# A change to a kernel

A Trainium2 kernel in raw Bass. Each change is traced through the code before it is run; then its result is given, and at the end why.

## The inputs

From the reference program:

~~~python
kernel_name = 'mk_prb_d1_jaxref_r4_2dd148'
~~~

The reference program's inputs, by name, type and shape:

~~~text
L0_attn_x: float32 [4, 1024, 256]
L0_attn_Wq: float32 [256, 256]
L0_attn_bq: float32 [256]
L0_attn_Wk: float32 [256, 256]
L0_attn_bk: float32 [256]
L0_attn_Wv: float32 [256, 256]
L0_attn_bv: float32 [256]
L0_attn_Wo: float32 [256, 256]
L0_attn_bo: float32 [256]
L0_ffn_router_w: float32 [16, 256]
L0_ffn_router_b: float32 [16]
L0_ffn_w1: float32 [1024, 256]
L0_ffn_b1: float32 [1024]
L0_ffn_w2: float32 [256, 1024]
L0_ffn_b2: float32 [256]
~~~

## The kernel

This version passes the check below. Parts that the changes do not touch are left out, as marked.

~~~python
from contextlib import ExitStack
import numpy as np
import concourse.bass as bass
from concourse import mybir
F32 = mybir.dt.float32
BF16 = mybir.dt.bfloat16
I32 = mybir.dt.int32
ALU = mybir.AluOpType
ACT = mybir.ActivationFunctionType
AX = mybir.AxisListType
P = 128
B, T, D = 4, 1024, 256
H, HD = 16, 16
F, NBLK, TOPK = 1024, 16, 4
NT = T // P
KB = D // P
FB = F // P
GH = 4
NG = H // GH
GROUPS = B * NG
HALF = 512
QTR = 256
VW = HD + 1
OW = 32
NTERM = 6
NPIECE = 3
KROWS = NTERM * HD
SROWS = KROWS + NPIECE
Q_PIECE = (0, 1, 2, 0, 1, 0)
K_PIECE = (0, 0, 0, 1, 1, 2)
BIG = 1e30
LOWEST = -3e38
EPS = 1e-5
SCALE = 1.0 / float(HD) ** 0.5
RSQRT_MAGIC = float(0x5F3759DF)
NEWTON = 4
LN_STEPS = 2 * NT + 3 + 3 * NEWTON
UNITS = [(c, j) for c in range(2) for j in range(NT) if j * P < (c + 1) * HALF]
NU = len(UNITS)
MAXU = [(3, 0, 512), (2, 0, 384), (1, 0, 256), (0, 0, 128), (4, 0, 512), (5, 0, 512), (6, 0, 512), (7, 0, 512),
        (7, 1, 512), (6, 1, 384), (5, 1, 256), (4, 1, 128)]
HALF_OF = [i // 4 for i, c, w in MAXU]
S_SLOTS, M_SLOTS, P_SLOTS, STACKS = 3, 3, 4, 3
RUN = 3
STACK_INC = 16 * 2
PIECES_INC = 16 * 2 * NTERM
def chain(b, r):
    return b * 4 + r - 1
def diagonal(c, j):
    return j * P >= c * HALF
def hid(b, q, *blocks):
    return [("hid", b, q, m) for m in blocks]
def ffn(b, *tiles):
    return [("ffn", b, t) for t in tiles]
def proj(b, *halves):
    return [("proj", b, r, c) for r, c in halves]
def xnT_of(b, *pairs):
    return [("xnT", b, u) for u in pairs]
def values_of(b, *tiles):
    return [("v", b, t) for t in tiles]
def out_of(b, *pairs):
    return [("out", b, u) for u in pairs]
def yT_of(b):
    return [("yT", b, u) for u in range(4)]
COST = {"hid": 2 * 4 * QTR + QTR, "ffn": FB * 4 * D, "proj": KB * 4 * HALF, "v": KB * 4 * (D + NBLK),
        "xnT": 4 * 2 * P, "unselT": NT * P, "yT": 4 * 2 * P, "out": 4 * 4 * D, "oT": 4 * 2 * P, "maxT": P}
ON_S = ("xnT", "proj", "v", "hid", "yT")
FIRST = (xnT_of(0, 0, 1, 2, 3) + proj(0, (0, 0), (0, 1), (1, 0), (1, 1)) + values_of(0, *range(NT))
         + proj(0, (2, 0), (2, 1), (3, 0), (3, 1)) + [("unselT", 0)] + hid(0, 0, *range(FB)))
def after(k, works):
    return [(k, what) for what in works]
def turns(n):
    at = {(1, 1): [("maxT", n, 1)], (8, 1): [("oT", n, 0)]}
    if n:
        at[2, 1] = [("oT", n - 1, 1)]
    if n + 1 < GROUPS:
        at[8, 0] = [("maxT", n + 1, 0)]
    return at
def group_work(b, g):
    more = b + 1 < B
    w = []
    if g == 0:
        if b:
            w += after(0, [("unselT", b)] + hid(b, 0, 0, 1, 2)) + after(4, yT_of(b - 1))
            w += after(5, out_of(b - 1, 0, 1) + hid(b, 0, 3) + out_of(b - 1, 2, 3) + hid(b, 0, 4, 5, 6, 7))
        else:
            w += after(0, ffn(b, 3) + hid(b, 2, *range(FB)) + ffn(b, 4))
        if more:
            w += after(8 if b else 9, xnT_of(b + 1, 0, 1, 2, 3) + proj(b + 1, (0, 0), (0, 1)))
    elif g == 1:
        if more:
            w += after(0, proj(b + 1, (1, 0)))
        if b:
            w += after(2, ffn(b, 0))
        if more:
            w += after(3, proj(b + 1, (1, 1)))
        if b:
            w += after(4, ffn(b, 1) + hid(b, 1, *range(FB)) + ffn(b, 2))
        else:
            w += after(4, ffn(b, 5) + hid(b, 3, 0, 1, 2, 3, 4, 5))
        if more:
            w += after(9, proj(b + 1, (2, 0)))
    elif g == 2:
        if more:
            w += after(0, proj(b + 1, (2, 1)))
        if b:
            w += after(1, ffn(b, 3) + hid(b, 2, 0, 1))
        else:
            w += after(1, hid(b, 3, 6, 7))
        if more:
            w += after(4, proj(b + 1, (3, 0))) + after(5, proj(b + 1, (3, 1)))
        if b:
            w += after(6, hid(b, 2, 2, 3, 4, 5, 6, 7) + ffn(b, 4, 5))
        else:
            w += after(7, ffn(b, 6))
    else:
        if more:
            w += after(0, values_of(b + 1, *range(NT)))
        if b:
            w += after(0, hid(b, 3, *range(FB)) + ffn(b, 6, 7))
        else:
            w += after(6, ffn(b, 7))
    return w
def width(k):
    c, j = UNITS[k]
    return (c + 1) * HALF - max(c * HALF, j * P)
def pv_units(n, k):
    u = n * NU + k
    return range(u - RUN, u) if u and u % RUN == 0 else range(0)
def paced(works, at, fixed):
    read = [w + P for i, c, w in MAXU]
    total = sum(COST[what[0]] for _, what in works) + sum(fixed)
    done, gone = 0, 0
    for k in range(NU):
        for h in range(GH):
            gone += read[k]
            done += fixed[k * GH + h]
            last = k == NU - 1 and h == GH - 1
            at.setdefault((k, h), [])
            while works and (last or works[0][0] <= k and done + COST[works[0][1][0]] / 2
                             <= total * gone / (GH * sum(read))):
                at[k, h].append(works[0][1])
                done += COST[works.pop(0)[1][0]]
    return at
def group_fixed(n):
    columns = []
    for k in range(NU):
        for h in range(GH):
            columns += [2 * width(k) + (P if diagonal(*UNITS[k]) else 0)]
        columns[-1] += sum(4 * width(u % NU) for u in pv_units(n, k))
    return columns
FIRST_MAX = paced(after(0, ffn(0, 0, 1) + hid(0, 1, *range(FB)) + ffn(0, 2)),
                  {(8, 0): [("maxT", 0, 0)]}, [w for i, c, w in MAXU for _ in range(GH)])
WORK = [paced(group_work(n // NG, n % NG), turns(n), group_fixed(n)) for n in range(GROUPS)]
NORMALISED = {0: 1, 3: 2, 7: 3}
TURNED = {}
for _n in range(GROUPS):
    for (_k, _h), _works in WORK[_n].items():
        for _what in _works:
            if _what[0] == "proj" and _what[3] == 1:
                _at = (_n * NU + _k) * GH + _h + 3
                TURNED[_at // GH // NU, _at // GH % NU, _at % GH] = _what[1:3]
LAST = ([("oT", GROUPS - 1, 1)] + yT_of(B - 1) + out_of(B - 1, 0, 1, 2, 3))
S_ORDER = [what for what in FIRST if what[0] in ON_S]
M_ORDER = [what for what in FIRST if what[0] not in ON_S]
for _k in range(NU):
    for _h in range(GH):
        M_ORDER += [("max", 0, _k * GH + _h)]
        S_ORDER += [what for what in FIRST_MAX[_k, _h] if what[0] in ON_S]
        M_ORDER += [what for what in FIRST_MAX[_k, _h] if what[0] not in ON_S]
for _n in range(GROUPS):
    for _k in range(NU):
        for _h in range(GH):
            S_ORDER += [("score", _n, _k, _h)]
            if _n + 1 < GROUPS:
                M_ORDER += [("max", _n + 1, _k * GH + _h)]
            S_ORDER += [what for what in WORK[_n][_k, _h] if what[0] in ON_S]
            M_ORDER += [what for what in WORK[_n][_k, _h] if what[0] not in ON_S]
S_ORDER += [what for what in LAST if what[0] in ON_S]
M_ORDER += [what for what in LAST if what[0] not in ON_S]
S_COUNT = {what: n + 1 for n, what in enumerate(S_ORDER)}
M_COUNT = {what: n + 1 for n, what in enumerate(M_ORDER)}
class Ring:
    def __init__(self, order, slots):
        self.order, self.slots, self.n = order, slots, 0
    def take(self, *what):
        assert self.order[self.n] == what, (self.order[self.n], what)
        self.n += 1
        return (self.n - 1) % self.slots, self.n - 1
    def end(self):
        assert self.n == len(self.order)
def block_kernel(nc, x, wqT, bq, wkT, bk, wvT, bv, woT, bo, rwT, rb, w1T, b1, w2T, b2,
                 cos_c, sin_c, ident_c, identb_c, tri_c, sel_c, term_scratch, max_scratch, out):
    with ExitStack() as ctx:
        def sb(name, shape, dt=F32):
            return ctx.enter_context(nc.sbuf_tensor(name, shape, dt))
        def sem(name):
            return ctx.enter_context(nc.semaphore(name))
        s_bank = ctx.enter_context(nc.psum_tensor("s_bank", [P, S_SLOTS, HALF], F32))
        m_bank = ctx.enter_context(nc.psum_tensor("m_bank", [P, M_SLOTS, HALF], F32))
        o_bank = ctx.enter_context(nc.psum_tensor("o_bank", [P, 2, HALF], F32))
        x_sb = sb("x_sb", [P, NT, D])
        xnT = sb("xnT", [P, 2, KB, T])
# ... lines 204 to 229 left out
        yT = rope_sb[:, 0]
        oT = sb("oT", [P, HALF])
# ... lines 232 to 234 left out
        unselT = sb("unselT", [P, T], BF16)
# ... lines 236 to 259 left out
        wqk_in, wv_in, w1_in, w2_in, wo_in = (sem(n) for n in ("wqk_in", "wv_in", "w1_in", "w2_in", "wo_in"))
# ... lines 261 to 263 left out
        pad_set = sem("pad_set")
# ... lines 265 to 269 left out
        m_fill = sem("m_fill")
        m_out = sem("m_out")
# ... lines 272 to 274 left out
        turned = sem("turned")
# ... lines 276 to 293 left out
        def rope_pair(r):
            return rope_sb[:, r % 2, 0, :], rope_sb[:, r % 2, 1, :]
# ... lines 296 to 321 left out
            def load_acc(b, h):
                if b:
                    sp.wait_ge(stored[h], b * 16)
                t = slice(h * NT // 2, (h + 1) * NT // 2)
                sp.dma_start(acc[:, t, :], x_rows[b][:, t, :]).then_inc(acc_in[h], 16)
            def load_x(b):
                sp.wait_ge(s_out, S_COUNT["xnT", b - 1, NT // 2 - 1])
                sp.dma_start(x_sb[:], x_rows[b]).then_inc(x_in, 16)
            def store_out(b, h):
                sp.wait_ge(m_out, M_COUNT["out", b, 2 * h + 1])
                t = slice(h * NT // 2, (h + 1) * NT // 2)
                sp.dma_start(out_rows[b, :, t, :], acc[:, t, :]).then_inc(stored[h], 16)
# ... lines 334 to 412 left out
            def turn(b, r):
                y, y2 = rope_pair(r)
                pool.wait_ge(turned, chain(b, r))
                nc.gpsimd.tensor_tensor(y2, y2, sin_sb[:], ALU.mult).then_inc(rotated, 1)
                nc.gpsimd.tensor_tensor(y, y, cos_sb[:], ALU.mult).then_inc(rotated, 1)
            def low_piece(b, r):
                pool.wait_ge(mid_done, chain(b, r))
                _, y2 = rope_pair(r)
                nc.gpsimd.tensor_tensor(pieces[:, r % 2, 2, :], y2, pieces[:, r % 2, 1, :],
                                        ALU.subtract).then_inc(low_done, 1)
# ... lines 423 to 439 left out
            def normalise_x(b):
                pool.wait_ge(ln_step, (b + 1) * LN_STEPS)
                for t in range(NT):
                    nc.gpsimd.tensor_scalar(x_sb[:, t, :], x_sb[:, t, :], mv[:, t, 0:1], rstd[:, t:t + 1],
                                            ALU.subtract, ALU.mult).then_inc(xn_ready, 1)
# ... lines 445 to 463 left out
            def add_biases(b, h):
                t = slice(h * NT // 2, (h + 1) * NT // 2)
                pool.wait_ge(acc_in[h], b * 16 + 16)
                nc.gpsimd.tensor_tensor(acc[:, t, :], acc[:, t, :], bo_sb[:, None, :].broadcast_to([P, NT // 2, D]),
                                        ALU.add).then_inc(acc_ready[h], 1)
# ... lines 469 to 511 left out
        def _(act):
            ring = Ring(S_ORDER, S_SLOTS)
            def filled(*what):
                slot, n = ring.take(*what)
                act.wait_ge(s_fill, n + 1)
                return s_bank[:, slot, :]
            def first_high_piece(r, c):
                half = slice(c * HALF, (c + 1) * HALF)
                y, _ = rope_pair(r)
                act.wait_ge(first_rope, 2 * r + c + 1)
                nc.scalar.activation(pieces[:, r, 0, half], y[:, half], ACT.Copy).then_inc(first_high, 1)
            def first_mid_piece(r, c):
                half = slice(c * HALF, (c + 1) * HALF)
                _, y2 = rope_pair(r)
                act.wait_ge(first_rest, 2 * r + c + 1)
                nc.scalar.activation(pieces[:, r, 1, half], y2[:, half], ACT.Copy).then_inc(first_mid, 1)
            def take_xnT(b, u):
                t = slice(2 * u * P, 2 * (u + 1) * P)
                bank = filled("xnT", b, u)
                nc.scalar.activation(xnT[:, b % 2, :, t], bank.rearrange("p (k n) -> p k n", k=KB),
                                     ACT.Copy).then_inc(s_out, 1)
# ... lines 533 to 543 left out
            def take_v(b, t):
                bank = filled("v", b, t)
                nc.scalar.activation(v_sb[:, b % 2, t, :, 0:HD], bank[:, 0:D].rearrange("p (h d) -> p h d", h=H),
                                     ACT.Copy)
                nc.scalar.activation(raw_logits[:, t, :], bank[:, D:D + NBLK], ACT.Copy).then_inc(s_out, 1)
            def hidden(b, q, m):
                if m == 0 and (b or q):
                    act.wait_ge(m_fill, M_COUNT[("ffn", b, 2 * q - 1) if q else ("ffn", b - 1, NT - 1)])
                nc.scalar.activation(hT[:, m, :], filled("hid", b, q, m)[:, 0:QTR], ACT.Relu,
                                     bias=b1_sb[:, m:m + 1]).then_inc(s_out, 1)
            def take_yT(b, u):
                kb, h = u // 2, u % 2
                if b and u == 0:
                    act.wait_ge(m_fill, M_COUNT["out", b - 1, 3])
                if u == 0:
                    act.wait_ge(low_done, chain(min(b + 1, B - 1), 2))
                nc.scalar.activation(yT[:, kb, h * HALF:(h + 1) * HALF], filled("yT", b, u), ACT.Identity,
                                     bias=bv_sb[:, kb:kb + 1]).then_inc(s_out, 1)
            def take_o(n, c):
                act.wait_ge(pv_done, n * NU + (2 * RUN if c == 0 else NU))
                if n or c:
                    act.wait_ge(m_fill, M_COUNT[("oT", n, 0) if c else ("oT", n - 1, 1)])
                nc.scalar.activation(oT[:], o_bank[:, c, :], ACT.Copy).then_inc(o_out, 1)
            def exp(n, k, h):
                c, j = UNITS[k]
                w = (c + 1) * HALF - max(c * HALF, j * P)
                u = n * NU + k
                if h == 0 and u >= P_SLOTS:
                    act.wait_ge(pv_done, u - P_SLOTS + 1)
                nc.scalar.activation(probs[:, u % P_SLOTS, h, 0:w], filled("score", n, k, h)[:, 0:w], ACT.Exp,
                                     scale=SCALE).then_inc(s_out, 1)
            def take(what):
                if what[0] == "xnT":
                    take_xnT(*what[1:])
                elif what[0] == "proj":
                    take_projection(*what[1:])
                elif what[0] == "v":
                    take_v(*what[1:])
                elif what[0] == "hid":
                    hidden(*what[1:])
                elif what[0] == "yT":
                    take_yT(*what[1:])
# ... lines 586 to 593 left out
                    first_high_piece(0, 0)
                if what == ("proj", 0, 1, 0):
                    first_high_piece(0, 1)
                if what == ("v", 0, 0):
                    first_mid_piece(0, 0)
                if what == ("v", 0, 2):
                    first_high_piece(1, 0)
                if what == ("v", 0, 3):
                    first_mid_piece(0, 1)
                if what == ("v", 0, 5):
                    first_high_piece(1, 1)
                if what == ("v", 0, 6):
                    first_mid_piece(1, 0)
                if what == ("v", 0, 7):
                    first_mid_piece(1, 1)
            for k in range(NU):
                for h in range(GH):
                    for what in FIRST_MAX[k, h]:
                        take(what)
            for n in range(GROUPS):
                for k in range(NU):
                    for h in range(GH):
                        exp(n, k, h)
                        for what in WORK[n][k, h]:
                            take(what)
                        if n and (k, h) == (1, 0):
                            take_o(n - 1, 1)
                        if (k, h) == (7, 0):
                            take_o(n, 0)
            take_o(GROUPS - 1, 1)
            for what in LAST:
                take(what)
            ring.end()
        @block.tensor
        def _(pe):
            sring, mring = Ring(S_ORDER, S_SLOTS), Ring(M_ORDER, M_SLOTS)
            def s_free(*what):
                slot, n = sring.take(*what)
                if n >= S_SLOTS:
                    pe.wait_ge(s_out, n - S_SLOTS + 1)
                return s_bank[:, slot, :]
            def m_free(*what):
                slot, n = mring.take(*what)
                if n >= M_SLOTS:
                    pe.wait_ge(m_out, n - M_SLOTS + 1)
                return m_bank[:, slot, :]
            def turn_x(b, u):
                pe.wait_ge(xn_ready, b * NT + 2 * u + 2)
                bank = s_free("xnT", b, u)
                for k in range(KB):
                    for i in range(2):
                        at = (2 * k + i) * P
                        last = nc.tensor.transpose(bank[:, at:at + P], x_sb[:, 2 * u + i, k * P:(k + 1) * P], ident[:])
                last.then_inc(s_fill, 1)
            def project(b, r, c):
                mb, w = r // 2, (wq_sb, wk_sb)[r % 2]
                if r == 0:
                    pe.wait_ge(s_out, S_COUNT["xnT", b, NT // 2 - 1])
                bank = s_free("proj", b, r, c)
                for k in range(KB):
                    last = nc.tensor.matmul(bank, w[:, k, mb * P:(mb + 1) * P],
                                            xnT[:, b % 2, k, c * HALF:(c + 1) * HALF],
                                            start=(k == 0), stop=(k == KB - 1))
                last.then_inc(s_fill, 1)
            def values(b, t):
                bank = s_free("v", b, t)
                for k in range(KB):
                    last = nc.tensor.matmul(bank[:, 0:D + NBLK], xnT[:, b % 2, k, t * P:(t + 1) * P], wv_sb[:, k, :],
                                            start=(k == 0), stop=(k == KB - 1))
                last.then_inc(s_fill, 1)
            def turn_unselected(b):
                pe.wait_ge(unsel_ready, b + 1)
                bank = m_free("unselT", b)
                for t in range(NT):
                    last = nc.tensor.transpose(bank.bitcast(BF16)[0:NBLK, t * P:(t + 1) * P], unsel[:, t, :], identb[:])
                last.then_inc(m_fill, 1)
            def hidden(b, q, m):
                bank = s_free("hid", b, q, m)
                tokens = slice(q * QTR, (q + 1) * QTR)
                for k in range(KB):
                    nc.tensor.matmul(bank[:, 0:QTR], w1_sb[:, k, m * P:(m + 1) * P], xnT[:, b % 2, k, tokens],
                                     start=(k == 0), stop=False)
                if q == 0 and m == 0:
                    pe.wait_ge(m_out, M_COUNT["unselT", b])
                nc.tensor.matmul(bank[:, 0:QTR], sel[:, m, :], unselT[:, tokens], start=False,
                                 stop=True).then_inc(s_fill, 1)
            def ffn_tile(b, t):
                bank = m_free("ffn", b, t)
                for m in range(FB):
                    if t % 2 == 0:
                        pe.wait_ge(s_out, S_COUNT["hid", b, t // 2, m])
                    last = nc.tensor.matmul(bank[:, 0:D], hT[:, m, t % 2 * P:(t % 2 + 1) * P], w2_sb[:, m, :],
                                            start=(m == 0), stop=(m == FB - 1))
                last.then_inc(m_fill, 1)
            def max_unit(n, k, h):
                at = n % STACKS
                if k == 0 and h == 0:
                    pe.wait_ge(stacked[at], (n // STACKS + 1) * STACK_INC)
                i, c, w = MAXU[k]
                bank = m_free("max", n, k * GH + h)
                nc.tensor.matmul(bank[:, 0:w], q_st[0:KROWS, at, h, i * P:(i + 1) * P],
                                 k_st[0:KROWS, at, h, c * HALF:c * HALF + w], start=True, stop=True).then_inc(m_fill, 1)
            def turn_maxima(n, half):
                pe.wait_ge(max_pcs, 2 * n + half + 1)
                bank = m_free("maxT", n, half)
                nc.tensor.transpose(bank.bitcast(BF16)[0:NPIECE * GH * 4, 0:P],
                                    max_pc[:, half].rearrange("p k r -> p (k r)"), identb[:]).then_inc(m_fill, 1)
            def turn_o(n, c):
                pe.wait_ge(o_out, 2 * n + c + 1)
                bank = m_free("oT", n, c)
                for t in range(4):
                    last = nc.tensor.transpose(bank[:, t * P:(t + 1) * P], oT[:, t * P:(t + 1) * P], ident[:])
                last.then_inc(m_fill, 1)
            def turn_y(b, u):
                kb, h = u // 2, u % 2
                if u == 0:
                    pe.wait_ge(m_out, M_COUNT["oT", b * NG + NG - 1, 1])
                bank = s_free("yT", b, u)
                for t in range(4):
                    last = nc.tensor.transpose(bank[:, t * P:(t + 1) * P], y_sb[:, 4 * h + t, kb * P:(kb + 1) * P],
                                               ident[:])
                last.then_inc(s_fill, 1)
            def out_tiles(b, u):
                if u == 0:
                    pe.wait_ge(s_out, S_COUNT["yT", b, 3])
                bank = m_free("out", b, u)
                for i in range(2):
                    t = 2 * u + i
                    for k in range(KB):
                        last = nc.tensor.matmul(bank[:, i * D:(i + 1) * D], yT[:, k, t * P:(t + 1) * P],
                                                wo_sb[:, k, :], start=(k == 0), stop=(k == KB - 1))
                last.then_inc(m_fill, 1)
            def score(n, k, h):
                c, j = UNITS[k]
                at = n % STACKS
                q0 = max(c * HALF, j * P)
                w = (c + 1) * HALF - q0
                if j == 0 and h == 0:
                    pe.wait_ge(max_rows[c], (n + 1) * 16)
                bank = s_free("score", n, k, h)
                last = nc.tensor.matmul(bank[:, 0:w], k_st[0:SROWS, at, h, j * P:(j + 1) * P],
                                        q_st[0:SROWS, at, h, q0:q0 + w], start=True, stop=not diagonal(c, j))
                if diagonal(c, j):
                    last = nc.tensor.matmul(bank[:, 0:P], tri_k, identb[:], start=False, stop=True)
                last.then_inc(s_fill, 1)
            def pv(u):
                n, k = u // NU, u % NU
                b, g = n // NG, n % NG
                c, j = UNITS[k]
                q0 = max(c * HALF, j * P) - c * HALF
                pe.wait_ge(s_out, S_COUNT["score", n, k, GH - 1])
                if j == 0 and n:
                    pe.wait_ge(o_out, 2 * n - 1 + c)
                for h in range(GH):
                    last = nc.tensor.matmul(o_bank[h * OW:h * OW + VW, c, q0:HALF], v_sb[:, b % 2, j, g * GH + h, :],
                                            probs[:, u % P_SLOTS, h, 0:HALF - q0], start=(j == 0),
                                            stop=(j == 4 * c + 3), tile_position=(0, h * OW))
                last.then_inc(pv_done, 1)
            def work(what):
                if what[0] == "xnT":
                    turn_x(*what[1:])
                elif what[0] == "proj":
                    project(*what[1:])
                elif what[0] == "v":
                    values(*what[1:])
                elif what[0] == "unselT":
                    turn_unselected(*what[1:])
                elif what[0] == "hid":
                    hidden(*what[1:])
                elif what[0] == "ffn":
                    ffn_tile(*what[1:])
                elif what[0] == "maxT":
                    turn_maxima(*what[1:])
                elif what[0] == "oT":
                    turn_o(*what[1:])
                elif what[0] == "yT":
                    turn_y(*what[1:])
                elif what[0] == "out":
                    out_tiles(*what[1:])
            pe.wait_ge(ident_in, 16)
            for what in FIRST:
                if what == ("proj", 0, 0, 0):
                    pe.wait_ge(wqk_in, 32)
                if what == ("v", 0, 0):
                    pe.wait_ge(wv_in, 32)
                if what == ("unselT", 0):
                    pe.wait_ge(mask_in, 48)
                if what == ("hid", 0, 0, 0):
                    pe.wait_ge(w1_in, 16)
                work(what)
            pe.wait_ge(wo_in, 16)
            pe.wait_ge(ones_set, 3)
            for k in range(NU):
                for h in range(GH):
                    max_unit(0, k, h)
                    for what in FIRST_MAX[k, h]:
                        if what == ("ffn", 0, 0):
                            pe.wait_ge(w2_in, 16)
                        work(what)
            pe.wait_ge(pad_set, 4)
            for n in range(GROUPS):
                for k in range(NU):
                    for h in range(GH):
                        score(n, k, h)
                        if n + 1 < GROUPS:
                            max_unit(n + 1, k, h)
                        if h == GH - 1:
                            for u in pv_units(n, k):
                                pv(u)
                        for what in WORK[n][k, h]:
                            work(what)
            for u in pv_units(GROUPS, 0):
                pv(u)
            for what in LAST:
                work(what)
            sring.end()
            mring.end()
        @block.vector
        def _(dve):
            ring = Ring(M_ORDER, M_SLOTS)
            ln_steps = [0]
            steps = [0]
            def filled(*what):
                slot, n = ring.take(*what)
                dve.wait_ge(m_fill, n + 1)
                return m_bank[:, slot, :]
            def link(ins):
                steps[0] += 1
                ins.then_inc(dve_step, 1)
                dve.wait_ge(dve_step, steps[0])
            def ln_link(ins):
                ln_steps[0] += 1
                ins.then_inc(ln_step, 1)
                dve.wait_ge(ln_step, ln_steps[0])
            def ln_stats(b, *tiles):
                for t in tiles:
                    if b == 0 and t == 0:
# ... lines 831 to 835 left out
            def ln_variance():
                dve.wait_ge(ln_step, ln_steps[0])
                for t in range(NT):
                    ln_steps[0] += 1
                    nc.vector.bn_aggr(mv[:, t, :], stats[:, t, :]).then_inc(ln_step, 1)
                dve.wait_ge(ln_step, ln_steps[0])
                ln_link(nc.vector.tensor_scalar(var[:], mv[:, :, 1], EPS, None, ALU.add))
            def ln_guess():
                ln_link(nc.vector.tensor_scalar(guess[:], var[:].bitcast(I32), 1, None, ALU.logical_shift_right))
                ln_link(nc.vector.tensor_scalar(rstd[:].bitcast(I32), guess[:], -1.0, RSQRT_MAGIC, ALU.mult, ALU.add))
            def ln_newton():
                ln_link(nc.vector.tensor_tensor(square[:], rstd[:], rstd[:], ALU.mult))
                ln_link(nc.vector.scalar_tensor_tensor(square[:], square[:], -0.5, var[:], ALU.mult, ALU.mult))
                ln_link(nc.vector.scalar_tensor_tensor(rstd[:], square[:], 1.5, rstd[:], ALU.add, ALU.mult))
            def ln_factors():
                ln_variance()
                ln_guess()
                for _ in range(NEWTON):
                    ln_newton()
            def ln_part(b, k, h):
                if k < 2:
                    ln_stats(b, 4 * k + h)
                elif (k, h) == (2, 0):
                    ln_variance()
                elif (k, h) == (2, 2):
                    ln_guess()
                elif 3 <= k < 3 + NEWTON and h == 1:
                    ln_newton()
            def ln_apply(*tiles):
                for t in tiles:
                    nc.vector.tensor_scalar(x_sb[:, t, :], x_sb[:, t, :], mv[:, t, 0:1], rstd[:, t:t + 1],
                                            ALU.subtract, ALU.mult).then_inc(xn_ready, 1)
            def turn_halves(b, r):
                y, y2 = rope_pair(r)
                if b:
                    dve.wait_ge(low_done, chain(b, r - 2))
                dve.wait_ge(s_out, S_COUNT["proj", b, r, 1])
                nc.vector.stream_shuffle(y2, y, [p ^ (HD // 2) for p in range(32)]).then_inc(turned, 1)
            def first_rotation(r, c):
                half = slice(c * HALF, (c + 1) * HALF)
                y, y2 = (x[:, half] for x in rope_pair(r))
                dve.wait_ge(s_out, S_COUNT["proj", 0, r, c])
                link(nc.vector.stream_shuffle(y2, y, [p ^ (HD // 2) for p in range(32)]))
                nc.vector.tensor_tensor(y2, y2, sin_sb[:, half], ALU.mult)
                link(nc.vector.tensor_tensor(y, y, cos_sb[:, half], ALU.mult))
                nc.vector.tensor_tensor(y, y, y2, ALU.add).then_inc(first_rope, 1)
            def first_remainder(r, c):
                half = slice(c * HALF, (c + 1) * HALF)
                y, y2 = (x[:, half] for x in rope_pair(r))
                dve.wait_ge(first_high, 2 * r + c + 1)
                nc.vector.tensor_tensor(y2, y, pieces[:, r, 0, half], ALU.subtract).then_inc(first_rest, 1)
            def first_low_piece(r, c):
                half = slice(c * HALF, (c + 1) * HALF)
                _, y2 = rope_pair(r)
                dve.wait_ge(first_mid, 2 * r + c + 1)
                nc.vector.tensor_tensor(pieces[:, r, 2, half], y2[:, half], pieces[:, r, 1, half],
                                        ALU.subtract).then_inc(first_low, 1)
            def route_logits(b):
                dve.wait_ge(s_out, S_COUNT["v", b, NT - 1])
                link(nc.vector.tensor_tensor(logits[:, :, 0:NBLK], raw_logits[:],
                                             rb_sb[:, None, :].broadcast_to([P, NT, NBLK]), ALU.add))
                for t in range(NT):
                    last = nc.vector.max(top8[:, t, :], logits[:, t, 0:NBLK])
                link(last)
            def route_top():
                link(nc.vector.tensor_copy(top4[:, :, 0:TOPK], top8[:, :, 0:TOPK]))
                for t in range(NT):
                    last = nc.vector.match_replace(marked[:, t, :], top4[:, t, :], logits[:, t, :], -LOWEST)
                link(last)
                nc.vector.tensor_tensor(unsel[:], marked[:, :, 0:NBLK], logits[:, :, 0:NBLK],
                                        ALU.is_equal).then_inc(unsel_ready, 1)
            def take_unselected(b):
                bank = filled("unselT", b)
                if b == 0:
                    dve.wait_ge(ones_set, 1)
                nc.vector.tensor_copy(unselT[0:NBLK, :], bank.bitcast(BF16)[0:NBLK, :]).then_inc(m_out, 1)
            def max_unit(n, k, h):
                i, c, w = MAXU[k]
                half, at = i // 4, i % 4
                if c == 1:
                    dve.wait_ge(m_out, M_COUNT["max", n, (4 + at) * GH + h])
                bank = filled("max", n, k * GH + h)
                to = row_max[:, n % 2, half, h, at:at + 1]
                if half and c == 0:
                    ins = nc.vector.tensor_reduce(part_max[:, h, at:at + 1], bank[:, 0:w], AX.X, ALU.max)
                else:
                    least = part_max[:, h, at:at + 1] if half else LOWEST
                    ins = nc.vector.tensor_tensor_reduce(bank[:, 0:w], bank[:, 0:w], tri[:, HALF - w:HALF],
                                                         1.0, least, ALU.add, ALU.max, to)
                ins.then_inc(m_out, 1)
            def copy_maxima(n, half):
                bank = filled("maxT", n, half)
                if n:
                    dve.wait_ge(max_out[half], n * 16)
                nc.vector.tensor_copy(max_pcT[:, half, :],
                                      bank.bitcast(BF16)[0:NPIECE * GH * 4, 0:P]).then_inc(m_out, 1)
            def add_ffn(b, t):
                bank = filled("ffn", b, t)
                dve.wait_ge(acc_ready[t // 4], b + 1)
                nc.vector.tensor_tensor(acc[:, t, :], acc[:, t, :], bank[:, 0:D], ALU.add).then_inc(m_out, 1)
            def normalise(n, c):
                b, g = n // NG, n % NG
                bank = filled("oT", n, c).rearrange("p (t h v) -> p t h v", t=4, h=GH)
                if b and g == 0 and c == 0:
                    dve.wait_ge(s_fill, S_COUNT["yT", b - 1, 3])
                elif n == 0 and c == 0:
                    dve.wait_ge(ones_set, 4)
                link(nc.vector.reciprocal(recip[:, c], bank[:, :, :, HD]))
                o = y_sb[:, 4 * c:4 * c + 4, g * GH * HD:(g + 1) * GH * HD].rearrange("p t (h d) -> p t h d", h=GH)
                nc.vector.tensor_tensor(o, bank[:, :, :, 0:HD],
                                        recip[:, c, :, :, None].broadcast_to([P, 4, GH, HD]),
                                        ALU.mult).then_inc(m_out, 1)
            def add_out(b, u):
                bank = filled("out", b, u)
                if u == 0:
                    dve.wait_ge(m_out, M_COUNT["ffn", b, NT - 1])
                nc.vector.tensor_tensor(acc[:, 2 * u:2 * u + 2, :], acc[:, 2 * u:2 * u + 2, :],
                                        bank.rearrange("p (i n) -> p i n", i=2), ALU.add).then_inc(m_out, 1)
            def take(what):
                if what[0] == "unselT":
                    take_unselected(*what[1:])
                elif what[0] == "ffn":
                    add_ffn(*what[1:])
                elif what[0] == "maxT":
                    copy_maxima(*what[1:])
                elif what[0] == "oT":
                    normalise(*what[1:])
                elif what[0] == "out":
                    add_out(*what[1:])
            ln_stats(0, *range(NT))
            nc.vector.memset(logits[:], LOWEST).then_inc(pad_set, 1)
            nc.vector.memset(top4[:], LOWEST).then_inc(pad_set, 1)
            ln_factors()
            ln_apply(*range(NT))
            nc.vector.memset(o_bank[:, 0, :], 0.0).then_inc(pad_set, 1)
            nc.vector.memset(o_bank[:, 1, :], 0.0).then_inc(pad_set, 1)
            dve.wait_ge(rope_in, 32)
            first_rotation(0, 0)
# ... lines 974 to 977 left out
            first_low_piece(0, 0)
            first_rotation(1, 1)
            first_low_piece(0, 1)
            first_remainder(1, 0)
            first_remainder(1, 1)
            first_low_piece(1, 0)
            first_low_piece(1, 1)
            dve.wait_ge(bias_in, 16 * 5)
            dve.wait_ge(pad_set, 4)
            route_logits(0)
            route_top()
            take_unselected(0)
            turn_halves(0, 2)
            turn_halves(0, 3)
            dve.wait_ge(mask_in, 48)
            for k in range(NU):
                for h in range(GH):
                    max_unit(0, k, h)
                    for what in FIRST_MAX[k, h]:
                        take(what)
            for n in range(GROUPS):
                b, g = n // NG, n % NG
                for k in range(NU):
                    for h in range(GH):
                        if n + 1 < GROUPS:
                            max_unit(n + 1, k, h)
                        for what in WORK[n][k, h]:
                            take(what)
                        if n in NORMALISED:
                            ln_part(NORMALISED[n], k, h)
                        if (n, k, h) in TURNED:
                            turn_halves(*TURNED[n, k, h])
                        if b + 1 < B and g == NG - 1 and (k, h) == (10, 0):
                            route_logits(b + 1)
                        if b + 1 < B and g == NG - 1 and (k, h) == (11, 0):
                            route_top()
            for what in LAST:
                take(what)
            ring.end()
def constants():
    theta = np.power(np.float32(2500), (np.float32(-2.0) * np.arange(HD // 2, dtype=np.float32) / np.float32(HD)),
                     dtype=np.float32)
    angle = (np.arange(1, T + 1, dtype=np.float32)[:, None] * theta[None, :]).astype(np.float64)
    lane = np.arange(P) % (HD // 2)
    sign = np.where(np.arange(P) % HD < HD // 2, -1.0, 1.0)
    cos = np.cos(angle).T[lane].astype(np.float32)
    sin = (np.sin(angle).T[lane] * sign[:, None]).astype(np.float32)
    tri = np.zeros((P, HALF), np.float32)
    tri[:, HALF - P:] = np.where(np.arange(P)[None, :] > np.arange(P)[:, None], -BIG, 0.0)
    sel = np.zeros((P, FB, P), np.float32)
    for m in range(FB):
# ... lines 1029 to 1034 left out
def kernel(**inputs):
# ... lines 1036 to 1048 left out
    args = [nc.dram_tensor(k, v.shape, mybir.dt.from_np(v.dtype), kind="ExternalInput").ap()
            for k, v in arrays.items()]
    pieces = nc.dram_tensor("term_scratch", [2, 4, P // HD, NTERM, HD, T], BF16, kind="Internal").ap()
    scratch = nc.dram_tensor("max_scratch", [2, NPIECE * GH * 4, P], BF16, kind="Internal").ap()
    out = nc.dram_tensor("out", [B * T, D], F32, kind="ExternalOutput").ap()
# ... lines 1054 to 1057 left out
~~~

## The check

Each version is built for the chip and then run in the instruction-level simulator with its race detector on. The run must end, and the outputs must be finite and agree with the reference within bounds. A version can fail by a data race, a semaphore race, a deadlock, NaN or inf, wrong values, a read of memory that it has not written, or a refusal by the build. The simulator fills memory that was never written with NaN and refuses most reads of bytes that still belong to an earlier tile.

## Change 1, to the kernel above

~~~diff
--- before.py
+++ after.py
@@ -42,6 +42,7 @@
 HALF_OF = [i // 4 for i, c, w in MAXU]
 S_SLOTS, M_SLOTS, P_SLOTS, STACKS = 3, 3, 4, 3
 RUN = 3
+AHEAD = NU * GH + 8
 STACK_INC = 16 * 2
 PIECES_INC = 16 * 2 * NTERM
 def chain(b, r):
@@ -51,7 +52,7 @@
 def hid(b, q, *blocks):
     return [("hid", b, q, m) for m in blocks]
 def ffn(b, *tiles):
-    return [("ffn", b, t) for t in tiles]
+    return [("ffn", b, t, part) for t in tiles for part in range(2)]
 def proj(b, *halves):
     return [("proj", b, r, c) for r, c in halves]
 def xnT_of(b, *pairs):
@@ -62,7 +63,7 @@
     return [("out", b, u) for u in pairs]
 def yT_of(b):
     return [("yT", b, u) for u in range(4)]
-COST = {"hid": 2 * 4 * QTR + QTR, "ffn": FB * 4 * D, "proj": KB * 4 * HALF, "v": KB * 4 * (D + NBLK),
+COST = {"hid": 2 * 4 * QTR + QTR, "ffn": FB // 2 * 4 * D, "proj": KB * 4 * HALF, "v": KB * 4 * (D + NBLK),
         "xnT": 4 * 2 * P, "unselT": NT * P, "yT": 4 * 2 * P, "out": 4 * 4 * D, "oT": 4 * 2 * P, "maxT": P}
 ON_S = ("xnT", "proj", "v", "hid", "yT")
 FIRST = (xnT_of(0, 0, 1, 2, 3) + proj(0, (0, 0), (0, 1), (1, 0), (1, 1)) + values_of(0, *range(NT))
@@ -124,60 +125,119 @@
 def width(k):
     c, j = UNITS[k]
     return (c + 1) * HALF - max(c * HALF, j * P)
-def pv_units(n, k):
-    u = n * NU + k
-    return range(u - RUN, u) if u and u % RUN == 0 else range(0)
-def paced(works, at, fixed):
-    read = [w + P for i, c, w in MAXU]
-    total = sum(COST[what[0]] for _, what in works) + sum(fixed)
-    done, gone = 0, 0
-    for k in range(NU):
-        for h in range(GH):
-            gone += read[k]
-            done += fixed[k * GH + h]
-            last = k == NU - 1 and h == GH - 1
-            at.setdefault((k, h), [])
-            while works and (last or works[0][0] <= k and done + COST[works[0][1][0]] / 2
-                             <= total * gone / (GH * sum(read))):
-                at[k, h].append(works[0][1])
-                done += COST[works.pop(0)[1][0]]
-    return at
-def group_fixed(n):
-    columns = []
-    for k in range(NU):
-        for h in range(GH):
-            columns += [2 * width(k) + (P if diagonal(*UNITS[k]) else 0)]
-        columns[-1] += sum(4 * width(u % NU) for u in pv_units(n, k))
-    return columns
-FIRST_MAX = paced(after(0, ffn(0, 0, 1) + hid(0, 1, *range(FB)) + ffn(0, 2)),
-                  {(8, 0): [("maxT", 0, 0)]}, [w for i, c, w in MAXU for _ in range(GH)])
-WORK = [paced(group_work(n // NG, n % NG), turns(n), group_fixed(n)) for n in range(GROUPS)]
+READ_M = {"ffn": 800, "oT": 1250, "maxT": 500, "unselT": 1500, "out": 1450}
+READ_S = {"hid": 900, "xnT": 1250, "proj": 1400, "v": 850, "yT": 1400}
+def arrange():
+    steps = []
+    clock, m_read, s_read = 0, [0] * M_SLOTS, [0] * S_SLOTS
+    maxima = [("max", n, j) for n in range(GROUPS) for j in range(NU * GH)]
+    scored, maxed, summed = 0, 0, 0
+    placed = {}
+    def to_vector(columns, reads):
+        nonlocal clock
+        clock = max(clock, m_read[-M_SLOTS]) + columns
+        m_read.append(max(m_read[-1], clock + 400) + reads)
+    def to_scalar(columns, reads):
+        nonlocal clock
+        clock = max(clock, s_read[-S_SLOTS]) + columns
+        s_read.append(max(s_read[-1], clock + 400) + reads)
+    def do_max():
+        nonlocal maxed
+        what = maxima[maxed]
+        w = MAXU[what[2] // GH][2]
+        steps.append(what)
+        maxed += 1
+        to_vector(w, 5 * w // 2 + 290)
+        placed[maxed] = m_read[-1] + 24000
+    def do_score(n, k, h):
+        nonlocal scored
+        steps.append(("score", n, k, h))
+        scored += 1
+        w = width(k)
+        to_scalar(w + (P if diagonal(*UNITS[k]) else 0), 11 * w // 5 + 60)
+    def do_run():
+        nonlocal summed, clock
+        clock = max(clock, s_read[-1]) + 500
+        for u in range(summed, summed + RUN):
+            steps.append(("pv", u))
+            clock += 4 * width(u % NU)
+        summed += RUN
+    def do_work(works):
+        nonlocal clock
+        what = works.pop(0)
+        steps.append(what)
+        if what[0] == "ffn":
+            clock = max(clock, m_read[-M_SLOTS + 1]) + COST["ffn"]
+            if maxed < len(maxima):
+                do_max()
+            steps.append(works.pop(0))
+            to_vector(COST["ffn"], READ_M["ffn"])
+            return 2 * COST["ffn"]
+        if what[0] in ON_S:
+            to_scalar(COST[what[0]], READ_S[what[0]])
+        else:
+            to_vector(COST[what[0]], READ_M[what[0]])
+        return COST[what[0]]
+    def max_ready():
+        return maxed < len(maxima) and maxed < scored + AHEAD and m_read[-M_SLOTS] <= clock
+    def score_ready(n, k):
+        return s_read[-S_SLOTS] <= clock and (k not in (0, 4) or placed[n * NU * GH + (16 if k == 0 else 48)] <= clock)
+    works = ffn(0, 0, 1) + hid(0, 1, *range(FB)) + ffn(0, 2)
+    while maxed < 16 or not score_ready(0, 0):
+        if max_ready():
+            do_max()
+            if maxed == 20:
+                do_work([("maxT", 0, 0)])
+        elif works:
+            do_work(works)
+        else:
+            clock += 50
+    for n in range(GROUPS):
+        later, pinned = group_work(n // NG, n % NG), turns(n)
+        total, done = sum(COST[what[0]] for what in works + [what for _, what in later]), 0
+        for i in range(NU * GH):
+            k, h = i // GH, i % GH
+            while later and later[0][0] <= k:
+                works.append(later.pop(0)[1])
+            while True:
+                last_run = summed + RUN - 1
+                share = total * (i + 1) / (NU * GH)
+                run_ready = scored >= (last_run + 1) * GH
+                due = n * NU + k >= last_run + 2 or n * NU + k >= summed + P_SLOTS
+                if run_ready and (due or s_read[-1] <= clock):
+                    do_run()
+                elif max_ready():
+                    do_max()
+                elif works and done + COST[works[0][0]] / 2 <= share:
+                    done += do_work(works)
+                elif score_ready(n, k):
+                    do_score(n, k, h)
+                    break
+                elif works and done < share + 8000:
+                    done += do_work(works)
+                else:
+                    clock += 50
+            for what in pinned.get((k, h), []):
+                do_work([what])
+        while works:
+            do_work(works)
+    do_run()
+    return steps
+STEPS = arrange()
 NORMALISED = {0: 1, 3: 2, 7: 3}
 TURNED = {}
-for _n in range(GROUPS):
-    for (_k, _h), _works in WORK[_n].items():
-        for _what in _works:
-            if _what[0] == "proj" and _what[3] == 1:
-                _at = (_n * NU + _k) * GH + _h + 3
-                TURNED[_at // GH // NU, _at // GH % NU, _at % GH] = _what[1:3]
+_last = 0
+for _what in STEPS:
+    if _what[0] == "score":
+        _last = (_what[1] * NU + _what[2]) * GH + _what[3]
+    elif _what[0] == "proj" and _what[3] == 1:
+        _at = _last + 3
+        TURNED[_at // GH // NU, _at // GH % NU, _at % GH] = _what[1:3]
 LAST = ([("oT", GROUPS - 1, 1)] + yT_of(B - 1) + out_of(B - 1, 0, 1, 2, 3))
-S_ORDER = [what for what in FIRST if what[0] in ON_S]
-M_ORDER = [what for what in FIRST if what[0] not in ON_S]
-for _k in range(NU):
-    for _h in range(GH):
-        M_ORDER += [("max", 0, _k * GH + _h)]
-        S_ORDER += [what for what in FIRST_MAX[_k, _h] if what[0] in ON_S]
-        M_ORDER += [what for what in FIRST_MAX[_k, _h] if what[0] not in ON_S]
-for _n in range(GROUPS):
-    for _k in range(NU):
-        for _h in range(GH):
-            S_ORDER += [("score", _n, _k, _h)]
-            if _n + 1 < GROUPS:
-                M_ORDER += [("max", _n + 1, _k * GH + _h)]
-            S_ORDER += [what for what in WORK[_n][_k, _h] if what[0] in ON_S]
-            M_ORDER += [what for what in WORK[_n][_k, _h] if what[0] not in ON_S]
-S_ORDER += [what for what in LAST if what[0] in ON_S]
-M_ORDER += [what for what in LAST if what[0] not in ON_S]
+ORDER = FIRST + STEPS + LAST
+S_ORDER = [what for what in ORDER if what[0] in ON_S + ("score",)]
+M_ORDER = [what[:3] for what in ORDER
+           if what[0] not in ON_S + ("score", "pv") and (what[0] != "ffn" or what[3] == 1)]
 S_COUNT = {what: n + 1 for n, what in enumerate(S_ORDER)}
 M_COUNT = {what: n + 1 for n, what in enumerate(M_ORDER)}
 class Ring:
@@ -606,20 +666,16 @@
                     first_mid_piece(1, 0)
                 if what == ("v", 0, 7):
                     first_mid_piece(1, 1)
-            for k in range(NU):
-                for h in range(GH):
-                    for what in FIRST_MAX[k, h]:
-                        take(what)
-            for n in range(GROUPS):
-                for k in range(NU):
-                    for h in range(GH):
-                        exp(n, k, h)
-                        for what in WORK[n][k, h]:
-                            take(what)
-                        if n and (k, h) == (1, 0):
-                            take_o(n - 1, 1)
-                        if (k, h) == (7, 0):
-                            take_o(n, 0)
+            for what in STEPS:
+                if what[0] == "score":
+                    n, k, h = what[1:]
+                    exp(n, k, h)
+                    if n and (k, h) == (1, 0):
+                        take_o(n - 1, 1)
+                    if (k, h) == (7, 0):
+                        take_o(n, 0)
+                else:
+                    take(what)
             take_o(GROUPS - 1, 1)
             for what in LAST:
                 take(what)
@@ -677,14 +733,21 @@
                     pe.wait_ge(m_out, M_COUNT["unselT", b])
                 nc.tensor.matmul(bank[:, 0:QTR], sel[:, m, :], unselT[:, tokens], start=False,
                                  stop=True).then_inc(s_fill, 1)
-            def ffn_tile(b, t):
-                bank = m_free("ffn", b, t)
-                for m in range(FB):
+            def ffn_tile(b, t, part):
+                if part == 0:
+                    n = M_COUNT["ffn", b, t] - 1
+                    bank = m_bank[:, n % M_SLOTS, :]
+                    if n >= M_SLOTS:
+                        pe.wait_ge(m_out, n - M_SLOTS + 1)
+                else:
+                    bank = m_bank[:, mring.take("ffn", b, t)[0], :]
+                for m in range(part * FB // 2, (part + 1) * FB // 2):
                     if t % 2 == 0:
                         pe.wait_ge(s_out, S_COUNT["hid", b, t // 2, m])
                     last = nc.tensor.matmul(bank[:, 0:D], hT[:, m, t % 2 * P:(t % 2 + 1) * P], w2_sb[:, m, :],
                                             start=(m == 0), stop=(m == FB - 1))
-                last.then_inc(m_fill, 1)
+                if part == 1:
+                    last.then_inc(m_fill, 1)
             def max_unit(n, k, h):
                 at = n % STACKS
                 if k == 0 and h == 0:
@@ -783,27 +846,19 @@
                 work(what)
             pe.wait_ge(wo_in, 16)
             pe.wait_ge(ones_set, 3)
-            for k in range(NU):
-                for h in range(GH):
-                    max_unit(0, k, h)
-                    for what in FIRST_MAX[k, h]:
-                        if what == ("ffn", 0, 0):
-                            pe.wait_ge(w2_in, 16)
-                        work(what)
-            pe.wait_ge(pad_set, 4)
-            for n in range(GROUPS):
-                for k in range(NU):
-                    for h in range(GH):
-                        score(n, k, h)
-                        if n + 1 < GROUPS:
-                            max_unit(n + 1, k, h)
-                        if h == GH - 1:
-                            for u in pv_units(n, k):
-                                pv(u)
-                        for what in WORK[n][k, h]:
-                            work(what)
-            for u in pv_units(GROUPS, 0):
-                pv(u)
+            for what in STEPS:
+                if what == ("ffn", 0, 0, 0):
+                    pe.wait_ge(w2_in, 16)
+                if what == ("pv", 0):
+                    pe.wait_ge(pad_set, 4)
+                if what[0] == "score":
+                    score(*what[1:])
+                elif what[0] == "max":
+                    max_unit(what[1], what[2] // GH, what[2] % GH)
+                elif what[0] == "pv":
+                    pv(what[1])
+                else:
+                    work(what)
             for what in LAST:
                 work(what)
             sring.end()
@@ -990,27 +1045,22 @@
             turn_halves(0, 2)
             turn_halves(0, 3)
             dve.wait_ge(mask_in, 48)
-            for k in range(NU):
-                for h in range(GH):
-                    max_unit(0, k, h)
-                    for what in FIRST_MAX[k, h]:
-                        take(what)
-            for n in range(GROUPS):
-                b, g = n // NG, n % NG
-                for k in range(NU):
-                    for h in range(GH):
-                        if n + 1 < GROUPS:
-                            max_unit(n + 1, k, h)
-                        for what in WORK[n][k, h]:
-                            take(what)
-                        if n in NORMALISED:
-                            ln_part(NORMALISED[n], k, h)
-                        if (n, k, h) in TURNED:
-                            turn_halves(*TURNED[n, k, h])
-                        if b + 1 < B and g == NG - 1 and (k, h) == (10, 0):
-                            route_logits(b + 1)
-                        if b + 1 < B and g == NG - 1 and (k, h) == (11, 0):
-                            route_top()
+            for what in STEPS:
+                if what[0] == "max":
+                    max_unit(what[1], what[2] // GH, what[2] % GH)
+                elif what[0] == "score":
+                    n, k, h = what[1:]
+                    b, g = n // NG, n % NG
+                    if n in NORMALISED:
+                        ln_part(NORMALISED[n], k, h)
+                    if (n, k, h) in TURNED:
+                        turn_halves(*TURNED[n, k, h])
+                    if b + 1 < B and g == NG - 1 and (k, h) == (10, 0):
+                        route_logits(b + 1)
+                    if b + 1 < B and g == NG - 1 and (k, h) == (11, 0):
+                        route_top()
+                elif what[0] != "ffn" or what[3] == 1:
+                    take(what[:3])
             for what in LAST:
                 take(what)
             ring.end()
~~~

### Trace

1. The diff, in order.
 - `AHEAD = NU * GH + 8`: a new limit on how far maxima run ahead of scores.
 - `ffn(...)` gives two parts per tile and `COST["ffn"]` halves. This touches `m_bank`, `hT` and `M_COUNT`.
 - `paced`, `group_fixed`, `FIRST_MAX` and `WORK` are replaced by `arrange()`, which builds one list `STEPS`. It fixes the order of `max`, `score`, `pv`, `maxT`, `oT` and the rest on ScalarE, TensorE and VectorE.
 - `TURNED`, `S_ORDER` and `M_ORDER` are derived from `STEPS`.
 - ScalarE, TensorE and VectorE loops walk `STEPS`. `ffn_tile` takes `part`. The `pad_set` wait moves to `("pv", 0)`.

2. Sizes. `UNITS` has 4 units with c=0 and 8 with c=1, so NU=12, NU*GH=48, AHEAD=56. MAXU has 12 units. Indices 0..15 complete half 0. Half 1 is started by k=4..7 (16..31, into `part_max`) and finished by k=8..11 (32..47, into `row_max[..., 1, ...]`).

3. Split ffn. Part 0 takes slot `(M_COUNT-1) % 3` and waits `m_out >= n-2`; one `max` follows, then part 1. The tile's M index is one after that max, so the max uses slot n-1, another 2 KiB bank. Does its `start=True` clear the tile's bits? The Trainium skill's PSUM page limits the clear to the written bank, so no. Part 0's wait for n-2 is stronger than the max's own wait for n-3. For the second part `start=(m == 0)` is false at m=4, so it accumulates. `("ffn", b, t)` keys exist because `M_ORDER` uses `what[:3]`. This place holds.

4. Stacks. Max (n+2, 0) needs `maxed = 48(n+2) < scored + 56`, so scored is at least 48n+41. Slot (n+2)%3 belonged to group n-1, whose scores are already issued. `load_stacks` is left out; by the printed order no cycle arises here.

5. `row_max[:, n % 2]`: max (n+2, 0) rewrites the buffer of group n. `maxT(n, 1)` is pinned at score (n,1,1), before score 48n+41, and VectorE's copy waits for its fill, behind TensorE's `max_pcs` wait. Reuse is ordered as long as maxT itself can proceed.

6. `pinned = turns(n)` places `("maxT", n, 1)` after score (1,1), i=5, unconditionally. `turn_maxima` waits `max_pcs >= 2*n+half+1`. Previously all 48 maxima of group 0 were issued before the first score. Does `arrange` still issue all 48 by i=5 of group 0? Nothing in the placing loop checks this; `score_ready` tests `placed[...+48]` only at k=4. The model must be run.

7. Start: m_read = 0,0,0. Each 512-wide max adds 512 to clock and 1570 to the reader.
 - Max 1..3: clock 1536, m_read 2482, 4052, 5622. `m_read[-3]` = 2482 is past the clock, so ffn(0,0) goes: clock max(1536, 4052)+4096 = 8148; max 4: 8660, m 10630; second half: 12756, m 13956.
 - Max 5, 6 (w=384): clock 13524, m 16456. ffn(0,1) with max 7: clock 23782, m 24982. Max 8, 9: clock 24422, m 27162.
 - hid 1, then max 10..12: clock 27494, m 30172. hid 2, max 13, 14: clock 30054. hid 3, max 15, 16: clock 32614, m 34106, so `placed[16]` = 58106. Max 17: clock 33126.
 - hid 4, max 18..20: clock 36966, m 41052; maxT(0,0): clock 38040, m 41552.

8. Continuing.
 - hid 5, max 21: clock 40856. hid 6, max 22..24: clock 44696, m 48782. hid 7, max 25, 26: clock 48024, m 51922. hid 8, max 27, 28: clock 51352, m 55062.
 - ffn(0,2): clock max(51352, 53492)+4096 = 57588; max 29: 58100, m 60070; second half: clock 62196, m 63396.
 - The loop now ends: maxed = 29 >= 16 and `placed[16]` = 58106 <= 62196. Only 29 maxima are placed.

9. Group 0, total work 47104, about 981 per score.
 - i=0: max 30, 31 (clock 63220, m 66536). Work is refused since 2048 > 981. Score (0,0,0): clock 63860.
 - i=1: max 32; work refused, 2048 > 1962; score, clock 65012.
 - i=2: max 33; share 2944, so ffn(0,3) with max 34 runs, clock 76810, m 78010; max 35, 36 (clock 77834); score, 78474.
 - i=3: max 37, score, clock 79498.
 - i=4: `m_read[-3]` = 79580 exceeds 79498, so no max; score (0,1,0), clock 80010.
 - i=5: max 38, clock 80394; score (0,1,1). The pinned `("maxT", 0, 1)` follows.
 So 38 of 48 maxima precede it, ten short. A slip of one or two in this arithmetic does not change that.

10. What the engines do. TensorE reaches `turn_maxima(0, 1)` and waits `max_pcs >= 2`. Maxima 38..47 stand behind that wait in TensorE's own stream. VectorE follows the same list: `filled("maxT", 0, 1)` waits on `m_fill`, so no later maximum is reduced either. `split_maxima` is left out, but `max_pcs` 2 marks the pieces of half 1, whose last columns of `row_max` come only from units k=8..11, including k=10 and 11 which are wholly unissued. A split that waits for its inputs cannot post the count. Could it post without them? It would then read unwritten `row_max`; in the passing order the full set preceded maxT, and its wait is naturally the count of `("max", n, 47)`.

11. Other places. `pad_set` 4 is still waited before the first pv, the first matmul access to `o_bank`. ScalarE's `take_o` keeps its positions, and `take` has no printed branch for max or pv. pv(u) on TensorE comes only after its scores (`scored >= (last_run+1)*GH`), and the run is forced when `summed + P_SLOTS` is reached, before exp needs the slot. These look ordered.

12. Weighing. The TensorE, split and VectorE cycle in group 0 is fixed by the static list and occurs on every schedule, before any output. The left-out wait in `split_maxima` is the only unseen link. Forecast: the engines stop waiting on each other at maxT(0,1).

Verdict before the run: it deadlocks (chance of passing: 6 in 100).

### Result

The version deadlocked.

~~~text
DeadlockException: Deadlock detected!
simulate(): machine quiescent with 20 timeline(s) still parked — deadlock:
  core 0 I-10031: parked on SemWait { wait: SyncWait { sync_type: semaphore, id: 122, ant_name: Some("m_fill"), wait_mode: sem_ge_imm, wait_value: Some(45), wait_reg: None }, receive_overhead_ns: 7 }
  core 0 I-1194: parked on SemWait { wait: SyncWait { sync_type: semaphore, id: 120, ant_name: Some("s_fill"), wait_mode: sem_ge_imm, wait_value: Some(43), wait_reg: None }, receive_overhead_ns: 8 }
  core 0 I-125: parked on SemWait { wait: SyncWait { sync_type: semaphore, id: 123, ant_name: Some("m_out"), wait_mode: sem_ge_imm, wait_value: Some(45), wait_reg: None }, receive_overhead_ns: 0 }
  core 0 I-3738: parked on SemWait { wait: SyncWait { sync_type: semaphore, id: 144, ant_name: Some("max_pcs"), wait_mode: sem_ge_imm, wait_value: Some(2), wait_reg: None }, receive_overhead_ns: 12 }
  core 0 I-531: parked on SemWait { wait: SyncWait { sync_type: semaphore, id: 123, ant_name: Some("m_out"), wait_mode: sem_ge_imm, wait_value: Some(55), wait_reg: None }, receive_overhead_ns: 35 }
[cut]
~~~

## Trying a fix

Steps 9 and 10 found it. `m_fill` 45 is VectorE at `("maxT", 0, 1)`, after 38 maxima; `max_pcs` 2 is TensorE there. `m_out` 55 is the count of `("max", 0, 47)`, likely the left-out split. The same missing check affects the pinned `("maxT", n + 1, 0)`.

~~~diff
--- before.py
+++ after.py
@@ -219,4 +219,7 @@
                     clock += 50
             for what in pinned.get((k, h), []):
+                if what[0] == "maxT":
+                    while maxed < what[1] * NU * GH + (NU * GH if what[2] else 16):
+                        do_max()
                 do_work([what])
         while works:
~~~

Every pinned `maxT` now follows the 48 or 16 maxima its half needs, in the one list that TensorE, ScalarE and VectorE walk. The forced maxima stay below `scored + AHEAD`: 48n+48 against 48n+62, and 48n+64 against 48n+89. The main risk is a second fault that the first one hid, in the left-out waits of the stack loads, which the maxima of group n+2 now meet earlier. That risk is moderate, so a pass is likelier than not. Chance of passing: 77 in 100.

The patched version passed the check.

The run confirms the cure: each pinned `maxT` now follows its maxima in `STEPS`; on a chip the patched version was not run. Ten maxima are forced out in a row in group 0, past `max_ready`. The half 0 guard was not tested alone. The opening loop's `if maxed == 20` remains fragile: the `do_max()` inside an ffn tile can step over 20.

## Why change 1 failed

The deciding rule comes from the code and the message: an in-order stream cannot pass a wait whose increment needs later instructions of that stream. Before the change, the loops issued all 48 maxima of group 0 before any score, and those of each later group during the group before it, so the fixed position of the transpose was safe. The cycle is static, so a chip would hang too (not run).

The trace in hindsight. The forecast was right. Steps 9 and 10 decided it, and their count agrees with the parked values. Step 4 overstates one bound: `do_work` calls `do_max()` between the two ffn halves without the `AHEAD` test of `max_ready`, so `maxed < scored + 56` is not strict, and step 5 leans on the same bound. Neither touches the deadlock, and the patched version passed with that call in place. Step 3's "one `max` follows" holds only while `maxed < len(maxima)`; once the maxima are used up, part 1 follows part 0 directly, in the same slot. Step 10 rested on the left-out `split_maxima`; the wait for `m_out` 55 supports it, though the message does not name the issuing function. Step 11's remark on pv, `o_bank` and `take_o` is not contradicted, and no second fault showed in the run of the patched version.

To carry over. When a static schedule is rebuilt so that producers may lag, check each item still pinned to an old position: replay the list and check that every instruction of the same engine that its wait needs, directly or through other engines, is issued before it.
